# A change to a kernel

A Trainium2 kernel in raw Bass. Each change is traced through the code before it is run; then its result is given, and at the end why.

## The inputs

The reference program's inputs, by name, type and shape:

~~~text
x: float32 [3125, 256]
src: int32 [50000]
dst: int32 [50000]
edge_type_8: int32 [50000]
node_type_4: int32 [3125]
L0_gnn_Wk: float32 [4, 256, 256]
L0_gnn_bk: float32 [4, 256]
L0_gnn_Wq: float32 [4, 256, 256]
L0_gnn_bq: float32 [4, 256]
L0_gnn_Wv: float32 [4, 256, 256]
L0_gnn_bv: float32 [4, 256]
L0_gnn_Wa: float32 [4, 256, 256]
L0_gnn_ba: float32 [4, 256]
L0_gnn_rel_att: float32 [8, 8, 32, 32]
L0_gnn_rel_msg: float32 [8, 8, 32, 32]
L0_gnn_rel_pri: float32 [8, 8]
L0_gnn_skip: float32 [4]
L0_ffn_Wr: float32 [256, 8]
L0_ffn_br: float32 [8]
L0_ffn_ln_g: float32 [8, 256]
L0_ffn_ln_b: float32 [8, 256]
L0_ffn_W1: float32 [8, 256, 1024]
L0_ffn_b1: float32 [8, 1024]
L0_ffn_W2: float32 [8, 1024, 256]
L0_ffn_b2: float32 [8, 256]
L1_gnn_W1: float32 [256, 256]
L1_gnn_b1: float32 [256]
L1_gnn_W2: float32 [256, 256]
L1_gnn_b2: float32 [256]
L1_gnn_W_ih: float32 [768, 256]
L1_gnn_b_ih: float32 [768]
L1_gnn_W_hh: float32 [768, 256]
L1_gnn_b_hh: float32 [768]
L1_ffn_W_gat: float32 [256, 16]
L1_ffn_att_src: float32 [4, 4]
L1_ffn_att_dst: float32 [4, 4]
L1_ffn_b_gat: float32 [16]
L1_ffn_ln_gamma: float32 [16]
L1_ffn_ln_beta: float32 [16]
L1_ffn_W1: float32 [4, 256, 512]
L1_ffn_b1: float32 [4, 512]
L1_ffn_W2: float32 [4, 512, 256]
L1_ffn_b2: float32 [4, 256]
L1_ffn_edge_index: int32 [2, 32768]
~~~

## The kernel

This version passes the check below. Parts that the changes do not touch are left out, as marked.

~~~python
from contextlib import ExitStack, contextmanager
import numpy as np
import concourse.bass as bass
import concourse.mybir as mybir
F32 = mybir.dt.float32
BF16 = mybir.dt.bfloat16
I32 = mybir.dt.int32
U16 = mybir.dt.uint16
ALU = mybir.AluOpType
ACT = mybir.ActivationFunctionType
AX = mybir.AxisListType.X
P = 128
# ... lines 13 to 18 left out
SLOTS = 8
# ... lines 20 to 24 left out
def cdiv(a, b):
    return -(-a // b)
class Chain:
    def __init__(self, eng, sem, base=0):
        self.eng, self.sem, self.base, self.n = eng, sem, base, 0
# ... lines 30 to 44 left out
def led(eng, n, body):
    body(0, True)
    if n > 1:
        with eng.Fori(1, n, 1) as i:
            body(i, False)
def gate(eng, g, sem, value):
    eng.wait_ge(sem, value)
    eng.sem_inc(g.passed[eng.engine], 1)
# ... lines 53 to 62 left out
    used = []
    def sem(name):
        used.append(g.nc.alloc_semaphore(name))
        return used[-1]
    with ExitStack() as scope, g.nc.Block() as block:
        g.shared, g.block, g.scope, outer, g.sem = True, block, scope, g.sem, sem
        yield
    g.shared, g.sem = False, outer
# ... lines 71 to 76 left out
    g.ones = g.sb("ones", [P, 256])
# ... lines 78 to 115 left out
    ctx = g.scope
    def sb(name, shape, dt=F32):
        return ctx.enter_context(nc.sbuf_tensor(f"{tag}_{name}", shape, dt))
# ... lines 119 to 128 left out
    tiles = (digits - 1) // per_tile if per_tile else 1
# ... lines 130 to 137 left out
    loaded = g.sem(f"{tag}_loaded")
# ... lines 139 to 147 left out
    padded = g.sem(f"{tag}_padded")
# ... lines 149 to 219 left out
        ch.step(dve.scalar_tensor_tensor(out=t0[:, :], in0=t1[:, :], scalar=float(out_chunks), in1=t0[:, :],
                                         op0=ALU.mult, op1=ALU.add))
# ... lines 222 to 252 left out
    ctx = g.scope
    at = ctx.enter_context(g.nc.sbuf_tensor(f"{tag}_at", [P, SLOTS], I32))
    what = ctx.enter_context(g.nc.sbuf_tensor(f"{tag}_what", [P, SLOTS], I32))
    staged = g.sem(f"{tag}_staged")
# ... lines 257 to 306 left out
    rows = edges // e.raw_chunks
    assert rows * e.raw_chunks == edges and rows <= P
    ctx = g.scope
    def sb(name):
        return ctx.enter_context(nc.sbuf_tensor(f"{e.tag}_{name}", [P, e.raw_chunks], I32))
    s, d, t = sb("src"), sb("dst"), sb("typ")
    blank = g.sem(f"{e.tag}_blank")
    loaded = g.sem(f"{e.tag}_in")
    chain = g.sem(f"{e.tag}_pack")
# ... lines 316 to 319 left out
        for to, of in ((s, src), (d, dst), (t, etype)):
# ... lines 321 to 339 left out
    ctx = g.scope
    def sb(name):
        return ctx.enter_context(nc.sbuf_tensor(f"{e.tag}_{name}", [P, e.raw_chunks], I32))
    s, d = sb("src"), sb("dst")
    blank = g.sem(f"{e.tag}_blank")
    loaded = g.sem(f"{e.tag}_in")
    looped = g.sem(f"{e.tag}_looped")
    chain = g.sem(f"{e.tag}_pack")
# ... lines 348 to 351 left out
        for to, k in ((s, 0), (d, 1)):
# ... lines 353 to 372 left out
    used = (edges + g.tiles * (P - 1)) // P
# ... lines 374 to 382 left out
    nodes, dim = ins["x"].shape
    g = Program()
    g.shared = False
    g.nc, g.nodes, g.dim, g.tiles = nc, nodes, dim, cdiv(nodes, P)
    with ExitStack() as ctx:
        g.sb = lambda name, shape, dt=F32: ctx.enter_context(nc.sbuf_tensor(name, shape, dt))
        g.sem = lambda name: ctx.enter_context(nc.semaphore(name))
# ... lines 390 to 392 left out
        hgt = make_graph(g, "hgt", ins["src"].shape[0], 400, True)
# ... lines 394 to 408 left out
    ctx = g.scope
    def sb(name):
        return ctx.enter_context(nc.sbuf_tensor(f"{e.tag}_{name}", [P, n], I32))
    w, before, after, dst, t0 = sb("w"), sb("before"), sb("after"), sb("dsts"), sb("dt0")
    far = ctx.enter_context(nc.sbuf_tensor(f"{e.tag}_far", [P, n], F32))
    blank = g.sem(f"{e.tag}_edge_blank")
    loaded = g.sem(f"{e.tag}_edge_loaded")
    chain = g.sem(f"{e.tag}_derive")
# ... lines 417 to 453 left out
    loaded = g.sem("x_loaded")
# ... lines 455 to 467 left out
    tiles = g.tiles
    ctx = g.scope
    def sb(name, shape):
        return ctx.enter_context(nc.sbuf_tensor(f"{tag}_{name}", shape, F32))
# ... lines 472 to 474 left out
    chain = g.sem(f"{tag}_chain")
    var_ready = g.sem(f"{tag}_var_ready")
    std_ready = g.sem(f"{tag}_std_ready")
    done = g.sem(f"{tag}_done")
# ... lines 479 to 490 left out
        ch.step(dve.scalar_tensor_tensor(out=diff[:, :, :], in0=diff[:, :, :], scalar=0.25,
                                         in1=diff[:, :, :], op0=ALU.mult, op1=ALU.mult))
        ch.step(dve.scalar_tensor_tensor(out=var[:, :, :], in0=var[:, :, :], scalar=1.0 / g.dim,
                                         in1=diff[:, :, :], op0=ALU.mult, op1=ALU.add))
# ... lines 495 to 511 left out
    ctx = g.scope
    kind = ctx.enter_context(nc.sbuf_tensor("kind", [P, g.tiles], I32))
    blank, loaded, made = g.sem("kind_blank"), g.sem("kind_loaded"), g.sem("kind_made")
    shape = [P, g.tiles, types]
# ... lines 516 to 535 left out
    types, dim, _ = ins["L0_gnn_Wk"].shape
    rels, heads, dk, _ = ins["L0_gnn_rel_att"].shape
    halves = dim // P
    hh = heads // halves
    wide = 3 * dim
    ctx = g.scope
    def sb(name, shape, dt=F32):
        return ctx.enter_context(nc.sbuf_tensor(f"hp_{name}", shape, dt))
    def psum(name, shape):
        return ctx.enter_context(nc.psum_tensor(f"hp_{name}", shape, F32))
    w = sb("w", [P, types, halves, wide])
    bias = sb("bias", [types, wide])
# ... lines 548 to 565 left out
    steps = 2 * halves * 2
# ... lines 567 to 686 left out
def gather_rows(pool, g, chunks, sources, staged, used, stage_base=0, used_base=0):
# ... lines 688 to 710 left out
    ctx = g.scope
# ... lines 712 to 715 left out
    hot_made, turned, copied, found = (g.sem(f"{tag}_{k}") for k in ("hot_made", "turned", "copied", "found"))
# ... lines 717 to 726 left out
    def copy(act, c, k, first):
        act.wait_ge(turned, c + 1)
        if not (first and k < deep):
            act.wait_ge(found, c + (1 - deep))
        act.copy(hot_t[:, k % deep, :], p_hot[:, k % 2, 0:P]).then_inc(copied, 1)
# ... lines 732 to 747 left out
    ctx = g.scope
# ... lines 749 to 751 left out
    staged, used, scored = g.sem("hs_staged"), g.sem("hs_used"), g.sem("hs_scored")
    got = [g.sem(f"hs_got{b}") for b in range(SLOTS)]
    make_hot, turn, copy, find, found, p_rows = dst_rows(g, "hq", e, q, g.dim)
    loops = e.chunks // SLOTS
# ... lines 756 to 798 left out
def segment_softmax(g, e, att, tiny):
# ... lines 800 to 802 left out
    groups = e.chunks // pieces
    length = groups * P
    tag = f"{e.tag}_sm"
    ctx = g.scope
    def sb(name, shape):
        return ctx.enter_context(nc.sbuf_tensor(f"{tag}_{name}", shape, F32))
    turned = sb("turned", [P, 3, groups, P])
# ... lines 810 to 815 left out
    rows = sb("rows", [1, 2 * P])
# ... lines 817 to 833 left out
    def _(dve):
# ... lines 835 to 847 left out
        def scan_pieces(data0, data1, op0, op1, least, neutral, back):
# ... lines 849 to 867 left out
            of = row_scan[:, :].rearrange("o (h c) -> o h c", h=heads)
# ... lines 869 to 912 left out
    def _(pe):
        def turn_body(i, first):
# ... lines 915 to 917 left out
            for n in range(3):
                mm = pe.transpose(p_turn[:, n, :], stage[:, n, :], g.ident[:, :])
            mm.then_inc(s["turn_done"], 1)
        led(pe, groups, turn_body)
        for r in range(1, rounds + 1):
            back = r % 2 == 0
# ... lines 924 to 938 left out
def hgt_sum(g, e, v_table, att, sums):
# ... lines 940 to 942 left out
    wide = g.dim + 1
    ctx = g.scope
    def sb(name, shape, dt=F32):
        return ctx.enter_context(nc.sbuf_tensor(f"ha_{name}", shape, dt))
# ... lines 947 to 952 left out
    staged, used, hot_made, counted = g.sem("ha_staged"), g.sem("ha_used"), g.sem("ha_hot"), g.sem("ha_counted")
    summed, added, begun = g.sem("ha_summed"), g.sem("ha_added"), g.sem("ha_begun")
# ... lines 955 to 962 left out
    def _(dve):
# ... lines 964 to 966 left out
        def add_batch(c, first):
            at = load_tiles(g, mybir.EngineType.DVE, e, c)
            for b in range(HALF):
# ... lines 970 to 972 left out
                to = sums[:, bass.ds(at[b], 1), :]
# ... lines 974 to 1009 left out
def hgt_update(g, ins, sums, y, type_hot, nodes_x):
    nc = g.nc
    types, dim, _ = ins["L0_gnn_Wa"].shape
    halves = dim // P
    ctx = g.scope
    def sb(name, shape, dt=F32):
        return ctx.enter_context(nc.sbuf_tensor(f"hu_{name}", shape, dt))
    w = sb("w", [P, types, halves, dim])
    bias = sb("bias", [types, dim])
# ... lines 1019 to 1033 left out
    shape = [P, g.tiles, types]
# ... lines 1035 to 1084 left out
    def _(pe):
        pe.wait_ge(s["loaded"], 16 * (types + 2))
        def body(t, first):
# ... lines 1088 to 1098 left out
            for k in range(types):
                for h in range(halves):
                    mm = pe.matmul(p_out[:, 0, 0:dim], xt[:, k * halves + h, :], w[:, k, h, :],
# ... lines 1102 to 1105 left out
def turn_nodes(g, tag, src, turned, weight, bias, product):
    nc = g.nc
    halves = g.dim // P
    n = weight.shape[1] if weight is not None else 0
    ctx = g.scope
    def sb(name, shape):
        return ctx.enter_context(nc.sbuf_tensor(f"{tag}_{name}", shape, F32))
    stage = sb("stage", [P, g.dim])
    now = sb("now", [P, halves, P])
# ... lines 1115 to 1117 left out
    if n:
        w = sb("w", [P, halves, n])
        b_row = sb("b_row", [1, n])
        p_prod = ctx.enter_context(nc.psum_tensor(f"{tag}_p_prod", [P, 1, 512], F32))
# ... lines 1122 to 1162 left out
    def _(pe):
        if n:
            pe.wait_ge(s["loaded"], 32)
        def body(t, first):
# ... lines 1167 to 1172 left out
            for h in range(halves):
                mm = pe.transpose(p_now[:, h, :], stage[:, h * P:(h + 1) * P], g.ident[:, :])
            mm.then_inc(s["turn_done"], 1)
            if n:
# ... lines 1177 to 1180 left out
                for h in range(halves):
                    mm = pe.matmul(p_prod[:, 0, 0:n], now[:, h, :], w[:, h, :], start=False,
# ... lines 1183 to 1186 left out
def top2_gates(g, tag, scores, gates):
    nc = g.nc
    n = scores.shape[2]
    shape = [P, g.tiles, n]
    ctx = g.scope
    def sb(name, width=n):
        return ctx.enter_context(nc.sbuf_tensor(f"{tag}_{name}", [P, g.tiles, width], F32))
    rest, is_top, pick = sb("rest"), sb("is_top"), [sb("pick0"), sb("pick1")]
    top, which = [sb("top0", 1), sb("top1", 1)], sb("which", 1)
    gap, ratio, first_w, second_w = sb("gap", 1), sb("ratio", 1), sb("first_w", 1), sb("second_w", 1)
    chain, gap_ready, ratio_ready = g.sem(f"{tag}_chain"), g.sem(f"{tag}_gap"), g.sem(f"{tag}_ratio")
    block = g.block
    @block.vector
    def _(dve):
        ch = Chain(dve, chain)
        count = g.count_f[:, 0:n].unsqueeze(1).to_broadcast(shape)
        of = scores
        for k in range(2):
# ... lines 1205 to 1212 left out
            if k == 0:
                ch.step(dve.scalar_tensor_tensor(out=rest[:, :, :], in0=pick[0][:, :, :], scalar=-BIG,
                                                 in1=scores[:, :, :], op0=ALU.mult, op1=ALU.add))
                of = rest
# ... lines 1217 to 1230 left out
def experts(g, tag, turned, gates, nodes_x, w1, b1, w2, b2, ln_g, ln_b):
    nc = g.nc
    count, dim, hidden = w1.shape
    halves, parts = dim // P, hidden // P
    span = 5
    groups = g.tiles // span
    wide = span * P
    cut = wide // 2
    assert groups * span == g.tiles and count % 2 == 0
    ctx = g.scope
    def sb(name, shape):
        return ctx.enter_context(nc.sbuf_tensor(f"{tag}_{name}", shape, F32))
    w1_sb, w2_sb = sb("w1", [P, 2, halves, hidden]), sb("w2", [P, 2, parts, dim])
    b1_sb, b2_sb = sb("b1", [P, 2, parts]), sb("b2", [1, 2, dim])
# ... lines 1245 to 1247 left out
    p_hid = ctx.enter_context(nc.psum_tensor(f"{tag}_p_hid", [P, 2, 2, 512], F32))
    p_out = ctx.enter_context(nc.psum_tensor(f"{tag}_p_out", [P, 2, 512], F32))
    names = ("norm_loaded", "xe_ready", "hid_done", "hid_ready", "out_done", "added")
    s = {k: g.sem(f"{tag}_{k}") for k in names}
    loaded = [g.sem(f"{tag}_loaded{k}") for k in range(2)]
# ... lines 1253 to 1262 left out
    def _(sp):
        if ln_g is not None:
            with nc.allow_non_contiguous_dma("a number per partition"):
# ... lines 1266 to 1268 left out
        def pair(i, first):
            for b in range(2):
                x = i * 2 + b
                if not first:
                    sp.wait_ge(s["added"], x * g.tiles - g.tiles)
# ... lines 1274 to 1278 left out
                with nc.allow_non_contiguous_dma("a number per partition"):
                    sp.dma_start(b1_sb[:, b, :], b1[one].rearrange("o (m p) -> p (o m)", p=P)).then_inc(
                        loaded[b], 16)
                sp.dma_start(b2_sb[:, b, :], b2[one]).then_inc(loaded[b], 16)
        led(sp, count // 2, pair)
    @block.vector
    def _(dve):
        if ln_g is not None:
            dve.wait_ge(s["norm_loaded"], 32)
        def body(n, gr, b, i, first):
            if ln_g is not None:
                if not first:
                    dve.wait_ge(s["hid_done"], n * parts)
                for h in range(halves):
                    at = bass.ds((i * 2 + b) * halves + h, 1)
                    dve.tensor_scalar(xe[:, h, :], turned[:, h, bass.ds(gr * wide, wide)], norm[:, 0, at],
                                      norm[:, 1, at], ALU.mult, ALU.add).then_inc(s["xe_ready"], 1)
            for j in range(span):
                t = gr * span + j
                dve.wait_ge(s["out_done"], n * span + (j + 1))
                if not (first and j == 0):
                    dve.wait_ge(s["added"], n * span + j)
                x_row = nodes_x[:, bass.ds(t, 1), :]
                dve.scalar_tensor_tensor(out=x_row, in0=p_out[:, j % 2:j % 2 + 1, 0:dim],
                                         scalar=gate_flat[:, bass.ds(t * count + (i * 2 + b), 1)],
                                         in1=x_row, op0=ALU.mult, op1=ALU.add).then_inc(s["added"], 1)
        each_group(dve, body)
        dve.wait_ge(s["added"], count * g.tiles)
    @block.scalar
    def _(act):
        def body(n, gr, b, i, first):
            for m in range(parts):
                act.wait_ge(s["hid_done"], n * parts + (m + 1))
                if m == 0 and not first:
                    act.wait_ge(s["out_done"], n * span)
                act.activation(hid[:, m, :].rearrange("p (k c) -> p k c", k=2), p_hid[:, m % 2, :, 0:cut],
                               ACT.Gelu, bias=b1_sb[:, b, m:m + 1]).then_inc(s["hid_ready"], 1)
        each_group(act, body)
    @block.tensor
    def _(pe):
        def body(n, gr, b, i, first):
# ... lines 1320 to 1322 left out
            for m in range(parts):
                if not (first and m < 2):
                    pe.wait_ge(s["hid_ready"], n * parts + (m - 1))
                for k in range(2):
                    for h in range(halves):
                        if ln_g is not None:
                            x = xe[:, h, k * cut:(k + 1) * cut]
                        else:
                            x = turned[:, h, bass.ds(gr * wide + k * cut, cut)]
                        mm = pe.matmul(p_hid[:, m % 2, k, 0:cut], w1_sb[:, b, h, m * P:(m + 1) * P], x,
                                       start=h == 0, stop=h == halves - 1)
                mm.then_inc(s["hid_done"], 1)
            for j in range(span):
                if j == 0:
                    pe.wait_ge(s["hid_ready"], n * parts + parts)
                if not (first and j < 2):
                    pe.wait_ge(s["added"], n * span + max(j - 1, 0))
                out = p_out[:, j % 2, 0:dim]
                pe.matmul(out, g.ones[0:1, 0:P], b2_sb[:, b, :], start=True, stop=False)
                for m in range(parts):
                    mm = pe.matmul(out, hid[:, m, j * P:(j + 1) * P], w2_sb[:, b, m, :], start=False,
                                   stop=m == parts - 1)
# ... lines 1345 to 1351 stand in the diff
    groups = tiles // span
# ... lines 1353 to 1412 stand in the diff
    def _(pe):
        pe.wait_ge(s["loaded"], 16 * 8)
        for r in range(blocks // per_round):
            for h in range(halves):
# ... lines 1417 to 1447 stand in the diff
                c = step * e.chunks + i * SLOTS + b
                if b % HALF == 0:
                    pe.wait_ge(s["hot_made"], step * (2 * loops) + i * 2 + (b // HALF + 1))
                pe.wait_ge(got[b], step * (loops * 16) + i * 16 + 16)
                if not (first and b < 2):
                    pe.wait_ge(s["added"], c - 1)
                for h in range(halves):
# ... lines 1455 to 1531 stand in the diff
            if not first:
                dve.wait_ge(s["added"], c)
            to = message[:, :, bass.ds(tile * P, P)]
            dve.tensor_tensor(to, to, p_msg[:, b, 0:halves * P].rearrange("p (h n) -> p h n", h=halves),
                              ALU.add).then_inc(s["added"], 1)
        def add_batch(i_c, first, step):
            at = load_tiles(g, mybir.EngineType.DVE, e, i_c)
            for b in range(HALF):
                add(i_c + b, at[b], b % 2, first and b == 0, step)
        def sum_edges(i, first, step):
            for h in range(2):
                i_c = i * SLOTS + h * HALF
                if not first:
                    dve.wait_ge(s["used"], step * e.chunks + (i_c - HALF))
# ... lines 1546 to 1581 stand in the diff
    halves = g.dim // P
    ctx = g.scope
    stage = ctx.enter_context(nc.sbuf_tensor(f"{tag}_stage", [P, halves, P], F32))
    p_back = ctx.enter_context(nc.psum_tensor(f"{tag}_p_back", [P, 1, 512], F32))
    staged, turn_done, added = g.sem(f"{tag}_staged"), g.sem(f"{tag}_turn_done"), g.sem(f"{tag}_added")
    block = g.block
    @block.vector
    def _(dve):
        def body(t, first):
            if not first:
                dve.wait_ge(turn_done, t)
            dve.tensor_scalar(stage[:, :, :], turned[:, :, bass.ds(t * P, P)], 1.0, None,
                              ALU.mult).then_inc(staged, 1)
            dve.wait_ge(turn_done, t + 1)
            row = nodes_x[:, bass.ds(t, 1), :]
            dve.tensor_tensor(row, row, p_back[:, :, 0:g.dim], ALU.add).then_inc(added, 1)
        led(dve, g.tiles, body)
        dve.wait_ge(added, g.tiles)
    @block.tensor
    def _(pe):
        def body(t, first):
            pe.wait_ge(staged, t + 1)
            if not first:
                pe.wait_ge(added, t)
            for h in range(halves):
                mm = pe.transpose(p_back[:, 0, h * P:(h + 1) * P], stage[:, h, :], g.ident[:, :])
            mm.then_inc(turn_done, 1)
        led(pe, g.tiles, body)
@phase
def gat_tables(g, ins, feats, src_table, to_row):
    nc = g.nc
    heads, per = ins["L1_ffn_att_src"].shape
    n = heads * per
    ctx = g.scope
    def sb(name, shape):
        return ctx.enter_context(nc.sbuf_tensor(f"gt_{name}", shape, F32))
# ... lines 1618 to 1620 left out
    loaded, chain, stored = g.sem("gt_loaded"), g.sem("gt_chain"), g.sem("gt_stored")
# ... lines 1622 to 1624 left out
    def _(sp):
        for k, v in enumerate((ins["L1_ffn_att_src"], ins["L1_ffn_att_dst"])):
            sp.dma_start(a[:, k, :], v.rearrange("(o h) x -> o (h x)", o=1).to_broadcast([P, n])).then_inc(
                loaded, 16)
        sp.wait_ge(ready, 1)
        sp.dma_start(src_table.rearrange("(t p) d -> p t d", p=P), from_row[:, :, :]).then_inc(stored, 16)
        sp.wait_ge(stored, 16)
    @block.vector
    def _(dve):
        ch = Chain(dve, chain)
        dve.wait_ge(loaded, 32)
        ch.step(dve.tensor_copy(from_row[:, :, 0:n], feats[:, :, :]))
        for k, to in enumerate((from_row[:, :, n:n + heads], to_row[:, :, :])):
            ch.step(dve.tensor_tensor(prod[:, :, :], feats[:, :, :],
                                      a[:, k, :].unsqueeze(1).to_broadcast([P, g.tiles, n]), ALU.mult))
            ch.step(dve.tensor_reduce(to, prod[:, :, :].rearrange("p t (h x) -> p t h x", h=heads), AX,
                                      ALU.add))
        dve.sem_inc(ready, 1)
@phase
def gat_scores(g, e, src_table, to_row, edge_feats, att):
# ... lines 1645 to 1647 left out
    ctx = g.scope
    def sb(name, shape, dt=F32):
        return ctx.enter_context(nc.sbuf_tensor(f"gs_{name}", shape, dt))
    from_rows = sb("from_rows", [P, SLOTS, n + heads])
    from_ids = sb("from_ids", [P, SLOTS], I32)
    both = sb("both", [P, SLOTS, heads])
    staged, used, kept, scored = g.sem("gs_staged"), g.sem("gs_used"), g.sem("gs_kept"), g.sem("gs_scored")
    got_from = [g.sem(f"gs_from{b}") for b in range(SLOTS)]
    make_hot, turn, copy, find, found, p_rows = dst_rows(g, "gd", e, to_row, heads)
    loops = e.chunks // SLOTS
    block = g.block
    @block.gpsimd
    def _(pool):
        led(pool, loops, gather_rows(pool, g, e.chunks, [(e.src_row, from_ids, src_table, from_rows, got_from)],
                                     staged, kept))
    @block.vector
    def _(dve):
        def body(i, first, last):
            for b in range(SLOTS):
# ... lines 1667 to 1672 left out
                dve.tensor_tensor(both[:, b, :], from_rows[:, b, n:n + heads], p_rows[:, b % 2, 0:heads],
                                  ALU.add).then_inc(used, 1)
                if b % HALF == HALF - 1:
                    slots = slice(b + 1 - HALF, b + 1)
                    at = bass.ds(i * SLOTS + (b + 1 - HALF), HALF)
# ... lines 1678 to 1702 left out
def gat_sum(g, e, edge_feats, att, sums):
# ... lines 1704 to 1706 left out
    ctx = g.scope
    hot = ctx.enter_context(nc.sbuf_tensor("gu_hot", [P, SLOTS, P], F32))
    p_sum = ctx.enter_context(nc.psum_tensor("gu_p_sum", [P, SLOTS, 512], F32))
    weighed, hot_made, summed, added = g.sem("gu_weighed"), g.sem("gu_hot_made"), g.sem("gu_summed"), g.sem("gu_added")
    block = g.block
    @block.vector
    def _(dve):
# ... lines 1714 to 1718 left out
        def add_batch(c, h, first):
            at = load_tiles(g, mybir.EngineType.DVE, e, c)
            for b in range(HALF):
# ... lines 1722 to 1724 left out
                to = sums[:, bass.ds(at[b], 1), :]
                bank = h * HALF + b
# ... lines 1727 to 1752 left out
def gat_router(g, ins, sums, scores):
    nc = g.nc
    heads, per = ins["L1_ffn_att_src"].shape
    n = heads * per
    shape = [P, g.tiles, n]
    ctx = g.scope
    def sb(name, s):
        return ctx.enter_context(nc.sbuf_tensor(f"gr_{name}", s, F32))
# ... lines 1761 to 1763 left out
    loaded, chain, var_ready, std_ready = (g.sem(f"gr_{k}") for k in ("loaded", "chain", "var", "std_ready"))
# ... lines 1765 to 1797 left out
def store_nodes(g, nodes_x, out):
    nc = g.nc
    whole = g.nodes // P
    stored = g.sem("out_stored")
    block = g.block
    @block.sync
    def _(sp):
        sp.dma_start(out[0:whole * P, :].rearrange("(t p) d -> p t d", p=P), nodes_x[:, 0:whole, :]).then_inc(
            stored, 16)
        sp.dma_start(out[whole * P:g.nodes, :], nodes_x[0:g.nodes - whole * P, whole, :]).then_inc(stored, 16)
        sp.wait_ge(stored, 32)
def build_rest(g, ins, out, hgt, gat):
    nc = g.nc
    padded = g.tiles * P
    halves = g.dim // P
    rels, heads = ins["L0_gnn_rel_pri"].shape
    types = ins["L0_gnn_skip"].shape[0]
    def table(name, shape):
        return nc.dram_tensor(name, shape, F32).ap()
    k_table, v_table = table("k_table", [rels * padded, g.dim]), table("v_table", [rels * padded, g.dim])
    h_table = table("h_table", [padded, g.dim])
    n_gat = ins["L1_ffn_W_gat"].shape[1]
    gat_heads = ins["L1_ffn_att_src"].shape[0]
    src_table = table("src_table", [padded, n_gat + gat_heads])
    node_shape = [P, g.tiles, g.dim]
    x = g.sb("nodes", node_shape)
    def scoped(own, name, shape):
        return own.enter_context(nc.sbuf_tensor(name, shape, F32))
    edge_memory(g, hgt)
    edge_memory(g, gat)
    with ExitStack() as own:
        for e in (hgt, gat):
            e.packed, e.words, e.place = (
                own.enter_context(nc.sbuf_tensor(f"{e.tag}_{name}", [P, e.raw_chunks], I32))
# ... lines 1832 to 1835 left out
        with together(g):
            load_nodes(g, ins["x"], x)
            load_types(g, ins["node_type_4"], type_hot)
            pack_typed(g, hgt, ins["src"], ins["dst"], ins["edge_type_8"])
            pack_looped(g, gat, ins["L1_ffn_edge_index"])
        rank_edges(g, hgt, 0)
        with together(g):
            scatter_edges(g, hgt, 0)
            rank_edges(g, gat, 0)
            layernorm(g, "ln0", x, y)
        with together(g):
            scatter_edges(g, gat, 0)
            rank_edges(g, hgt, 1)
        with together(g):
            scatter_edges(g, hgt, 1)
# ... lines 1851 to 1854 left out
        derive_edges(g, hgt)
        att = scoped(own, "att0", [P, hgt.chunks, heads])
        hgt_scores(g, hgt, q, k_table, att)
        segment_softmax(g, hgt, att, 0.0)
        sums = scoped(own, "sums0", [P, g.tiles, g.dim + 1])
        hgt_sum(g, hgt, v_table, att, sums)
        hgt_update(g, ins, sums, y, type_hot, x)
    with ExitStack() as own:
        count = ins["L0_ffn_Wr"].shape[1]
        gates = scoped(own, "gates0", [P, g.tiles, count])
        turned = scoped(own, "turned0", [P, halves, padded])
        with ExitStack() as inner:
            y = scoped(inner, "y1", node_shape)
            logits = scoped(inner, "logits0", [P, g.tiles, count])
            layernorm(g, "ln1", x, y)
            turn_nodes(g, "ro", y, None, ins["L0_ffn_Wr"], ins["L0_ffn_br"], logits)
            top2_gates(g, "g0", logits, gates)
            layernorm(g, "ln2", y, y)
            turn_nodes(g, "t0", y, turned, None, None, None)
        experts(g, "e0", turned, gates, x, ins["L0_ffn_W1"], ins["L0_ffn_b1"], ins["L0_ffn_W2"], ins["L0_ffn_b2"],
                ins["L0_ffn_ln_g"], ins["L0_ffn_ln_b"])
    with ExitStack() as own:
        state = scoped(own, "state", [P, halves, padded])
        with ExitStack() as inner:
# ... lines 1879 to 1885 stand in the diff
        turned = scoped(own, "turned1", [P, halves, padded])
        count = ins["L1_ffn_W1"].shape[0]
        gates = scoped(own, "gates1", [P, g.tiles, count])
        to_row = scoped(own, "to_row", [P, g.tiles, gat_heads])
        with ExitStack() as inner:
            y = scoped(inner, "y3", node_shape)
            feats = scoped(inner, "feats", [P, g.tiles, n_gat])
            layernorm(g, "ln4", x, y)
            turn_nodes(g, "t2", y, turned, ins["L1_ffn_W_gat"], None, feats)
            gat_tables(g, ins, feats, src_table, to_row)
        with ExitStack() as inner:
            att = scoped(inner, "att1", [P, gat.chunks, gat_heads])
            edge_feats = scoped(inner, "edge_feats", [P, gat.chunks, n_gat])
            sums = scoped(inner, "sums1", [P, g.tiles, n_gat])
            scores = scoped(inner, "scores", [P, g.tiles, count])
            gat_scores(g, gat, src_table, to_row, edge_feats, att)
            segment_softmax(g, gat, att, 1e-16)
            gat_sum(g, gat, edge_feats, att, sums)
            gat_router(g, ins, sums, scores)
            top2_gates(g, "g1", scores, gates)
        experts(g, "e1", turned, gates, x, ins["L1_ffn_W1"], ins["L1_ffn_b1"], ins["L1_ffn_W2"], ins["L1_ffn_b2"], None, None)
    store_nodes(g, x, out)
_INS = ['x', 'src', 'dst', 'edge_type_8', 'node_type_4', 'L0_gnn_Wk', 'L0_gnn_bk', 'L0_gnn_Wq', 'L0_gnn_bq',
        'L0_gnn_Wv', 'L0_gnn_bv', 'L0_gnn_Wa', 'L0_gnn_ba', 'L0_gnn_rel_att', 'L0_gnn_rel_msg', 'L0_gnn_rel_pri',
        'L0_gnn_skip', 'L0_ffn_Wr', 'L0_ffn_br', 'L0_ffn_ln_g', 'L0_ffn_ln_b', 'L0_ffn_W1', 'L0_ffn_b1',
        'L0_ffn_W2', 'L0_ffn_b2', 'L1_gnn_W1', 'L1_gnn_b1', 'L1_gnn_W2', 'L1_gnn_b2', 'L1_gnn_W_ih',
# ... lines 1912 to 1915 left out
def kernel(**inputs):
# ... lines 1917 to 1921 left out
    arrays, ins, outs = {}, {}, []
    for name in _INS:
        a = _np.ascontiguousarray(inputs[name])
        arrays[f"in_{name}_dram"] = a
        ins[name] = nc.dram_tensor(f"in_{name}_dram", a.shape, _mybir.dt.from_np(a.dtype), kind="ExternalInput").ap()
    for i, (shape, dtype) in enumerate(_OUTS):
        dt = _mybir.dt.from_np(_np.dtype(dtype))
        outs.append(nc.dram_tensor(f"out_{i}_dram", shape, dt, kind="ExternalOutput").ap())
    build(nc, ins, outs[0])
# ... lines 1931 to 1933 left out
~~~

## The check

Each version is built for the chip and then run in the instruction-level simulator with its race detector on. The run must end, and the outputs must be finite and agree with the reference within bounds. A version can fail by a data race, a semaphore race, a deadlock, NaN or inf, wrong values, a read of memory that it has not written, or a refusal by the build. The simulator fills memory that was never written with NaN and refuses most reads of bytes that still belong to an earlier tile.

## Change 1, to the kernel above

~~~diff
--- before.py
+++ after.py
@@ -1345,7 +1345,7 @@
                 mm.then_inc(s["out_done"], 1)
         each_group(pe, body)
 @phase
-def gated_graph(g, ins, e, state, steps, h_table):
+def gated_graph(g, ins, e, state, steps, h_table, nodes_x, x_saved):
     nc = g.nc
     dim, halves, tiles = g.dim, g.dim // P, g.tiles
     span = 5
@@ -1353,60 +1353,78 @@
     wide = span * P
     cut = wide // 2
     ends = 2 * groups
+    units = ends * halves
+    outs = 3 * halves
+    part = 400
+    parts = tiles * P // part
     loops = e.chunks // SLOTS
+    extra = loops - parts * outs
+    assert parts * part == tiles * P and extra >= 0
     mats = ((ins["L1_gnn_W1"], 1), (ins["L1_gnn_W2"], 1), (ins["L1_gnn_W_ih"], 3), (ins["L1_gnn_W_hh"], 3))
     blocks = sum(m for _, m in mats) * halves
     W1, W2, WI, WH = 0, dim, 2 * dim, 5 * dim
     ctx = g.scope
     def sb(name, shape, dt=F32):
         return ctx.enter_context(nc.sbuf_tensor(f"gg_{name}", shape, dt))
-    def psum(name, shape):
-        return ctx.enter_context(nc.psum_tensor(f"gg_{name}", shape, F32))
-    plain = sb("plain", [P, blocks, dim])
     w = sb("w", [P, halves, blocks * P])
     b1 = sb("b1", [P, halves])
-    b2 = sb("b2", [1, dim])
-    b_in, b_state = sb("b_in", [P, 3 * halves]), sb("b_state", [P, 3 * halves])
-    b_both = sb("b_both", [P, 3 * halves])
-    message = sb("message", [P, halves, tiles * P])
-    rows = sb("rows", [P, SLOTS, dim])
+    b2 = sb("b2", [P, dim])
+    b_in, b_state = sb("b_in", [P, outs]), sb("b_state", [P, outs])
+    b_both = sb("b_both", [P, outs])
+    from_state = sb("from_state", [P, outs, tiles * P])
     row_ids = sb("row_ids", [P, SLOTS], I32)
     hot = sb("hot", [P, SLOTS, P])
-    mid = sb("mid", [P, halves, wide])
-    h_out = sb("h_out", [P, span, dim])
-    gate_r, gate_z = sb("gate_r", [P, halves, cut]), sb("gate_z", [P, halves, cut])
-    fresh, move = sb("fresh", [P, halves, cut]), sb("move", [P, halves, cut])
-    p_big = psum("p_big", [P, 4, 512])
-    p_h = psum("p_h", [P, 2, 512])
-    p_msg = psum("p_msg", [P, 2, 512])
-    names = ("loaded", "turned", "turn_read", "summed_bias", "mid_done", "mid_ready", "h_done", "h_ready",
-             "h_stored", "staged", "used", "hot_made", "summed", "added", "cleared", "gru_done", "gates_made",
-             "reset_made", "fresh_made", "chain", "updated", "new_made")
+    mid = sb("mid", [P, 2, halves, wide])
+    shared = sb("shared", [P, 2 * span, dim])
+    rows = shared[:, 0:SLOTS, :]
+    gates = sb("gates", [P, 2, 2, cut])
+    fresh, move = sb("fresh", [P, 2, cut]), sb("move", [P, 2, cut])
+    p_all = ctx.enter_context(nc.psum_tensor("gg_p_all", [P, 6, 512], F32))
+    p_msg = ctx.enter_context(nc.psum_tensor("gg_p_msg", [P, 2, 512], F32))
+    in_x = nodes_x[:, :, :].rearrange("p t d -> p (t d)")
+    message = in_x.rearrange("p (h n) -> p h n", h=halves)
+    plain = nodes_x[:, 0:blocks, :]
+    names = ("saved", "loaded", "turned", "turn_read", "summed_bias", "mid_done", "mid_ready", "h_done", "h_ready",
+             "staged", "used", "hot_made", "added", "cleared", "state_done", "state_ready", "gru_done",
+             "gates_summed", "gates_made", "reset_made", "fresh_made", "chain", "updated", "restored")
     s = {k: g.sem(f"gg_{k}") for k in names}
     got = [g.sem(f"gg_got{b}") for b in range(SLOTS)]
+    stored = [g.sem(f"gg_stored{b}") for b in range(2)]
+    stores = [16 * cdiv(groups, 2), 16 * (groups // 2)]
     per_round = 4
     block = g.block
     @block.sync
     def _(sp):
+        sp.dma_start(x_saved.rearrange("(t p) d -> p t d", p=P), nodes_x[:, :, :]).then_inc(s["saved"], 16)
+        sp.wait_ge(s["saved"], 16)
         at = 0
-        for m, parts in mats:
-            sp.dma_start(plain[:, at:at + parts * halves, :], m.rearrange("(o p) i -> p o i", p=P)).then_inc(
+        for m, n in mats:
+            sp.dma_start(plain[:, at:at + n * halves, :], m.rearrange("(o p) i -> p o i", p=P)).then_inc(
                 s["loaded"], 16)
-            at += parts * halves
+            at += n * halves
         with nc.allow_non_contiguous_dma("a number per partition"):
             for to, of in ((b1, ins["L1_gnn_b1"]), (b_in, ins["L1_gnn_b_ih"]), (b_state, ins["L1_gnn_b_hh"])):
                 sp.dma_start(to[:, :], of.rearrange("(o p) -> p o", p=P)).then_inc(s["loaded"], 16)
-        sp.dma_start(b2[:, :], ins["L1_gnn_b2"].rearrange("(o n) -> o n", o=1)).then_inc(s["loaded"], 16)
+        sp.dma_start(b2[:, :], ins["L1_gnn_b2"].rearrange("(o n) -> o n", o=1).to_broadcast([P, dim])).then_inc(
+            s["loaded"], 16)
         with sp.Fori(0, steps, 1) as step:
-            with sp.Fori(0, groups, 1) as gr:
-                sp.wait_ge(s["h_ready"], step * tiles + gr * span + span)
-                sp.dma_start(h_table.rearrange("(n p) d -> p n d", p=P)[:, bass.ds(gr * span, span), :],
-                             h_out[:, :, :]).then_inc(s["h_stored"], 16)
-        sp.wait_ge(s["h_stored"], steps * groups * 16)
+            for gr in range(groups):
+                sp.wait_ge(s["h_ready"], step * tiles + (gr + 1) * span)
+                sp.dma_start(h_table.rearrange("(n p) d -> p n d", p=P)[:, gr * span:(gr + 1) * span, :],
+                             shared[:, gr % 2 * span:(gr % 2 + 1) * span, :]).then_inc(stored[gr % 2], 16)
+        for b in range(2):
+            sp.wait_ge(stored[b], steps * stores[b])
+        sp.wait_ge(s["updated"], steps * units + units)
+        sp.dma_start(nodes_x[:, :, :], x_saved.rearrange("(t p) d -> p t d", p=P)).then_inc(s["restored"], 16)
+        sp.wait_ge(s["restored"], 16)
     @block.gpsimd
     def _(pool):
+        pool.wait_ge(s["turn_read"], blocks // per_round * halves)
         with pool.Fori(0, steps, 1) as step:
-            gate(pool, g, s["h_stored"], step * (groups * 16) + groups * 16)
+            gate(pool, g, s["updated"], step * units + units)
+            pool.memset(in_x, 0.0).then_inc(s["cleared"], 1)
+            for b in range(2):
+                gate(pool, g, stored[b], step * stores[b] + stores[b])
             led(pool, loops, gather_rows(pool, g, e.chunks, [(e.src_row, row_ids, h_table, rows, got)],
                                          s["staged"], s["used"], step * (2 * loops), step * e.chunks))
     @block.tensor
@@ -1417,31 +1435,30 @@
                 if r or h:
                     pe.wait_ge(s["turn_read"], r * halves + h)
                 for k in range(per_round):
-                    mm = pe.transpose(p_big[:, 0, k * P:(k + 1) * P],
+                    mm = pe.transpose(p_all[:, 0, k * P:(k + 1) * P],
                                       plain[:, r * per_round + k, h * P:(h + 1) * P], g.ident[:, :])
                 mm.then_inc(s["turned"], 1)
         pe.wait_ge(s["turn_read"], blocks // per_round * halves)
-        def mid_out(m):
-            return p_big[:, 2 * m:2 * m + 2, 0:cut]
-        def nodes_to_h(gr, first, step):
-            n = step * groups + gr
+        def to_mid(gr, step):
+            pe.wait_ge(s["updated"], step * units + (2 * gr + 2) * halves)
             for m in range(halves):
-                if not first:
-                    pe.wait_ge(s["mid_ready"], (n - 1) * halves + (m + 1))
+                if gr:
+                    pe.wait_ge(s["mid_ready"], step * (groups * halves) + ((gr - 1) * halves + m + 1))
                 for k in range(2):
+                    at = gr * wide + k * cut
                     for h in range(halves):
-                        mm = pe.matmul(p_big[:, 2 * m + k, 0:cut], w[:, h, W1 + m * P:W1 + (m + 1) * P],
-                                       state[:, h, bass.ds(gr * wide + k * cut, cut)], start=h == 0,
-                                       stop=h == halves - 1)
+                        mm = pe.matmul(p_all[:, 2 * m + k, 0:cut], w[:, h, W1 + m * P:W1 + (m + 1) * P],
+                                       state[:, h, at:at + cut], start=h == 0, stop=h == halves - 1)
                 mm.then_inc(s["mid_done"], 1)
-            pe.wait_ge(s["mid_ready"], n * halves + halves)
+        def to_h(gr, step):
+            pe.wait_ge(s["mid_ready"], step * (groups * halves) + (gr + 1) * halves)
             for j in range(span):
-                if not (first and j < 2):
-                    pe.wait_ge(s["h_ready"], n * span + max(j - 1, 0))
-                pe.matmul(p_h[:, j % 2, 0:dim], g.ones[0:1, 0:P], b2[:, :], start=True, stop=False)
+                n = gr * span + j
+                if n >= 2:
+                    pe.wait_ge(s["h_ready"], step * tiles + (n - 1))
                 for h in range(halves):
-                    mm = pe.matmul(p_h[:, j % 2, 0:dim], mid[:, h, j * P:(j + 1) * P],
-                                   w[:, h, W2:W2 + dim], start=False, stop=h == halves - 1)
+                    mm = pe.matmul(p_all[:, 4 + n % 2, 0:dim], mid[:, gr % 2, h, j * P:(j + 1) * P],
+                                   w[:, h, W2:W2 + dim], start=h == 0, stop=h == halves - 1)
                 mm.then_inc(s["h_done"], 1)
         def sum_edges(i, first, step):
             for b in range(SLOTS):
@@ -1455,77 +1472,89 @@
                     mm = pe.matmul(p_msg[:, b % 2, h * P:(h + 1) * P], rows[:, b, h * P:(h + 1) * P],
                                    hot[:, b, :], start=True, stop=True)
                 mm.then_inc(s["used"], 1)
+        def of_state(n, m, first, step):
+            if not first:
+                pe.wait_ge(s["state_ready"], step * (parts * outs) + n * outs + (m + 1 - outs))
+            for h in range(halves):
+                mm = pe.matmul(p_all[:, m, 0:part], w[:, h, WH + m * P:WH + (m + 1) * P],
+                               state[:, h, bass.ds(n * part, part)], start=h == 0, stop=h == halves - 1)
+            mm.then_inc(s["state_done"], 1)
         def gru(n, first, step):
-            q = step * ends + n
-            now = bass.ds(n * cut, cut)
             for k in range(halves):
-                if not (first and k == 0):
-                    pe.wait_ge(s["gates_made"], (q * halves + k) * 2)
-                    pe.wait_ge(s["reset_made"], (q * halves + k) * 2)
-                for bank, col, both in ((0, 0, True), (1, dim, True)):
+                if not first:
+                    pe.wait_ge(s["reset_made"], step * (2 * units) + n * (2 * halves) + (2 * k - 1))
+                for i in range(3):
+                    col = WI + i * dim + k * P
                     for h in range(halves):
-                        pe.matmul(p_big[:, bank, 0:cut], w[:, h, WI + col + k * P:WI + col + (k + 1) * P],
-                                  message[:, h, now], start=h == 0, stop=False)
-                    for h in range(halves):
-                        pe.matmul(p_big[:, bank, 0:cut], w[:, h, WH + col + k * P:WH + col + (k + 1) * P],
-                                  state[:, h, now], start=False, stop=h == halves - 1)
-                col = 2 * dim + k * P
-                for bank, of, first_col in ((2, message, WI), (3, state, WH)):
-                    for h in range(halves):
-                        mm = pe.matmul(p_big[:, bank, 0:cut], w[:, h, first_col + col:first_col + col + P],
-                                       of[:, h, now], start=h == 0, stop=h == halves - 1)
+                        mm = pe.matmul(p_all[:, 3 * k + i, 0:cut], w[:, h, col:col + P],
+                                       message[:, h, bass.ds(n * cut, cut)], start=h == 0, stop=h == halves - 1)
                 mm.then_inc(s["gru_done"], 1)
         with pe.Fori(0, steps, 1) as step:
-            pe.wait_ge(s["updated"], step * (ends * halves) + 1)
-            led(pe, groups, lambda gr, first: nodes_to_h(gr, first, step))
-            led(pe, loops, lambda i, first: sum_edges(i, first, step))
+            pe.wait_ge(s["reset_made"], step * (2 * units) + 1)
+            to_mid(0, step)
+            for gr in range(groups):
+                if gr + 1 < groups:
+                    to_mid(gr + 1, step)
+                to_h(gr, step)
+            pe.wait_ge(s["h_ready"], step * tiles + tiles)
+            def beside(n, first):
+                for m in range(outs):
+                    of_state(n, m, first, step)
+                    sum_edges(n * outs + m, first and m == 0, step)
+            led(pe, parts, beside)
+            if extra:
+                with pe.Fori(0, extra, 1) as i:
+                    sum_edges(i + parts * outs, False, step)
             pe.wait_ge(s["added"], step * e.chunks + e.chunks)
+            pe.wait_ge(s["state_ready"], step * (parts * outs) + parts * outs)
             led(pe, ends, lambda n, first: gru(n, first, step))
     @block.scalar
     def _(act):
         for r in range(blocks // per_round):
             for h in range(halves):
                 act.wait_ge(s["turned"], r * halves + h + 1)
-                act.copy(w[:, h, r * per_round * P:(r + 1) * per_round * P], p_big[:, 0, :]).then_inc(
+                act.copy(w[:, h, r * per_round * P:(r + 1) * per_round * P], p_all[:, 0, :]).then_inc(
                     s["turn_read"], 1)
-        act.wait_ge(s["summed_bias"], 1)
-        def nodes_to_h(gr, first, step):
-            n = step * groups + gr
-            for m in range(halves):
-                act.wait_ge(s["mid_done"], n * halves + (m + 1))
-                if not first and m == 0:
-                    act.wait_ge(s["h_done"], n * span)
-                act.activation(mid[:, m, :].rearrange("p (k c) -> p k c", k=2),
-                               p_big[:, 2 * m:2 * m + 2, 0:cut], ACT.Relu, bias=b1[:, m:m + 1]).then_inc(
-                    s["mid_ready"], 1)
+        act.wait_ge(s["summed_bias"], 2)
+        def keep_state(n, m, step):
+            act.wait_ge(s["state_done"], step * (parts * outs) + n * outs + (m + 1))
+            act.activation(from_state[:, m, bass.ds(n * part, part)], p_all[:, m, 0:part], ACT.Identity,
+                           bias=b_both[:, m:m + 1]).then_inc(s["state_ready"], 1)
+        def make_gates(n, k, step):
+            act.wait_ge(s["gates_summed"], step * units + n * halves + (k + 1))
+            act.activation(gates[:, k, :, :], gates[:, k, :, :], ACT.Sigmoid).then_inc(s["gates_made"], 1)
+        def make_fresh(n, k, back, step):
+            act.wait_ge(s["reset_made"], step * (2 * units) + n * (2 * halves) + (2 * k + 3 - 2 * back))
+            k = (k - back) % halves
+            act.activation(fresh[:, k, :], move[:, k, :], ACT.Tanh,
+                           bias=b_in[:, 2 * halves + k:2 * halves + k + 1]).then_inc(s["fresh_made"], 1)
         def gru(n, first, step):
-            q = step * ends + n
             for k in range(halves):
-                act.wait_ge(s["gru_done"], q * halves + (k + 1))
-                if not first and k == 0:
-                    act.wait_ge(s["updated"], step * (ends * halves) + (n * halves + 1))
-                act.activation(gate_r[:, k, :], p_big[:, 0, 0:cut], ACT.Sigmoid,
-                               bias=b_both[:, k:k + 1]).then_inc(s["gates_made"], 1)
-                act.activation(gate_z[:, k, :], p_big[:, 1, 0:cut], ACT.Sigmoid,
-                               bias=b_both[:, halves + k:halves + k + 1]).then_inc(s["gates_made"], 1)
-                act.wait_ge(s["reset_made"], (q * halves + k) * 2 + 2)
-                act.activation(fresh[:, k, :], move[:, k, :], ACT.Tanh,
-                               bias=b_in[:, 2 * halves + k:2 * halves + k + 1]).then_inc(s["fresh_made"], 1)
+                make_gates(n, k, step)
+                if not (first and k == 0):
+                    make_fresh(n, k, 1, step)
         with act.Fori(0, steps, 1) as step:
-            led(act, groups, lambda gr, first: nodes_to_h(gr, first, step))
+            for gr in range(groups):
+                for m in range(halves):
+                    act.wait_ge(s["mid_done"], step * (groups * halves) + (gr * halves + m + 1))
+                    if gr >= 2 and m == 0:
+                        act.wait_ge(s["h_done"], step * tiles + (gr - 1) * span)
+                    act.activation(mid[:, gr % 2, m, :].rearrange("p (k c) -> p k c", k=2),
+                                   p_all[:, 2 * m:2 * m + 2, 0:cut], ACT.Relu, bias=b1[:, m:m + 1]).then_inc(
+                        s["mid_ready"], 1)
+            with act.Fori(0, parts, 1) as n:
+                for m in range(outs):
+                    keep_state(n, m, step)
             led(act, ends, lambda n, first: gru(n, first, step))
+            make_fresh(ends - 1, halves - 1, 0, step)
     @block.vector
     def _(dve):
         dve.wait_ge(s["loaded"], 16 * 8)
-        dve.tensor_tensor(b_both[:, :], b_in[:, :], b_state[:, :], ALU.add).then_inc(s["summed_bias"], 1)
-        dve.sem_inc(s["updated"], 1)
-        def nodes_to_h(gr, first, step):
-            n = step * groups + gr
-            if not first:
-                dve.wait_ge(s["h_stored"], n * 16)
-            for j in range(span):
-                dve.wait_ge(s["h_done"], n * span + (j + 1))
-                dve.tensor_copy(h_out[:, j, :], p_h[:, j % 2, 0:dim]).then_inc(s["h_ready"], 1)
+        rz, n_part = slice(0, 2 * halves), slice(2 * halves, outs)
+        dve.tensor_tensor(b_both[:, rz], b_in[:, rz], b_state[:, rz], ALU.add).then_inc(s["summed_bias"], 1)
+        dve.tensor_scalar(b_both[:, n_part], b_state[:, n_part], 1.0, None, ALU.mult).then_inc(s["summed_bias"], 1)
+        dve.sem_inc(s["updated"], units)
+        dve.sem_inc(s["reset_made"], 1)
         def add(i_c, tile, b, first, step):
             c = step * e.chunks + i_c
             dve.wait_ge(s["used"], c + 1)
@@ -1546,36 +1575,55 @@
                 batch_hot(dve, g, e, i_c, hot[:, h * HALF:(h + 1) * HALF, :]).then_inc(s["hot_made"], 1)
                 if not (first and h == 0):
                     add_batch(i_c - HALF, first and h == 1, step)
+        def sum_gates(n, k, step):
+            dve.wait_ge(s["gru_done"], step * units + n * halves + (k + 1))
+            both = from_state[:, 0:2 * halves, :].rearrange("p (i k) n -> p k i n", k=halves)
+            dve.tensor_tensor(gates[:, k, :, :], p_all[:, 3 * k:3 * k + 2, 0:cut],
+                              both[:, k, :, bass.ds(n * cut, cut)], ALU.add).then_inc(s["gates_summed"], 1)
+        def reset(n, k, step):
+            dve.wait_ge(s["gates_made"], step * units + n * halves + (k + 1))
+            to = move[:, k:k + 1, :]
+            dve.tensor_tensor(to, gates[:, k:k + 1, 0, :],
+                              from_state[:, 2 * halves + k:2 * halves + k + 1, bass.ds(n * cut, cut)],
+                              ALU.mult).then_inc(s["reset_made"], 1)
+            dve.wait_ge(s["reset_made"], step * (2 * units) + n * (2 * halves) + (2 * k + 2))
+            dve.tensor_tensor(to, to, p_all[:, 3 * k + 2:3 * k + 3, 0:cut], ALU.add).then_inc(s["reset_made"], 1)
+        def update(n, k, step):
+            done = step * (2 * units) + n * (2 * halves) + 2 * k
+            old = state[:, k, bass.ds(n * cut, cut)]
+            dve.wait_ge(s["fresh_made"], step * units + n * halves + (k + 1))
+            dve.tensor_tensor(move[:, k, :], old, fresh[:, k, :], ALU.subtract).then_inc(s["chain"], 1)
+            dve.wait_ge(s["chain"], done + 1)
+            dve.tensor_tensor(move[:, k, :], move[:, k, :], gates[:, k, 1, :], ALU.mult).then_inc(s["chain"], 1)
+            dve.wait_ge(s["chain"], done + 2)
+            dve.tensor_tensor(old, fresh[:, k, :], move[:, k, :], ALU.add).then_inc(s["updated"], 1)
         def gru(n, first, step):
-            q = step * ends + n
-            now = bass.ds(n * cut, cut)
-            per = 4
             for k in range(halves):
-                dve.wait_ge(s["gates_made"], (q * halves + k) * 2 + 2)
-                dve.scalar_tensor_tensor(out=move[:, k, :], in0=p_big[:, 3, 0:cut],
-                                         scalar=b_state[:, 2 * halves + k:2 * halves + k + 1],
-                                         in1=gate_r[:, k, :], op0=ALU.add, op1=ALU.mult).then_inc(
-                    s["reset_made"], 1)
-                dve.wait_ge(s["reset_made"], (q * halves + k) * 2 + 1)
-                dve.tensor_tensor(move[:, k, :], move[:, k, :], p_big[:, 2, 0:cut], ALU.add).then_inc(
-                    s["reset_made"], 1)
-            dve.wait_ge(s["fresh_made"], q * halves + halves)
-            old = state[:, :, now]
-            dve.tensor_tensor(move[:, :, :], old, fresh[:, :, :], ALU.subtract).then_inc(s["chain"], 1)
-            dve.wait_ge(s["chain"], q * 2 + 1)
-            dve.tensor_tensor(move[:, :, :], move[:, :, :], gate_z[:, :, :], ALU.mult).then_inc(s["chain"], 1)
-            dve.wait_ge(s["chain"], q * 2 + 2)
-            dve.tensor_tensor(old, fresh[:, :, :], move[:, :, :], ALU.add).then_inc(s["updated"], halves)
+                if not first:
+                    update(n - 1, k, step)
+                sum_gates(n, k, step)
+                if k:
+                    reset(n, k - 1, step)
+                elif not first:
+                    reset(n - 1, halves - 1, step)
         with dve.Fori(0, steps, 1) as step:
-            led(dve, groups, lambda gr, first: nodes_to_h(gr, first, step))
-            dve.wait_ge(s["h_done"], step * tiles + tiles)
-            dve.memset(message[:, :, :], 0.0).then_inc(s["cleared"], 1)
+            for n in range(tiles):
+                gr = n // span
+                if n % span == 0 and gr >= 2:
+                    dve.wait_ge(stored[gr % 2], step * stores[gr % 2] + gr // 2 * 16)
+                dve.wait_ge(s["h_done"], step * tiles + (n + 1))
+                dve.tensor_tensor(shared[:, n % (2 * span), :], p_all[:, 4 + n % 2, 0:dim], b2[:, :],
+                                  ALU.add).then_inc(s["h_ready"], 1)
             dve.wait_ge(s["cleared"], step + 1)
             led(dve, loops, lambda i, first: sum_edges(i, first, step))
             add_batch(e.chunks - HALF, False, step)
             dve.wait_ge(s["added"], step * e.chunks + e.chunks)
+            dve.wait_ge(s["state_ready"], step * (parts * outs) + parts * outs)
             led(dve, ends, lambda n, first: gru(n, first, step))
-        dve.wait_ge(s["updated"], steps * ends * halves + 1)
+            reset(ends - 1, halves - 1, step)
+            for k in range(halves):
+                update(ends - 1, k, step)
+        dve.wait_ge(s["updated"], steps * units + units)
 @phase
 def add_turned(g, tag, turned, nodes_x):
     nc = g.nc
@@ -1879,7 +1927,7 @@
             y = scoped(inner, "y2", node_shape)
             layernorm(g, "ln3", x, y)
             turn_nodes(g, "t1", y, state, None, None, None)
-        gated_graph(g, ins, hgt, state, 6, h_table)
+        gated_graph(g, ins, hgt, state, 6, h_table, x, table("x_saved", [padded, g.dim]))
         add_turned(g, "at", state, x)
     derive_edges(g, gat)
     with ExitStack() as own:
~~~

### Trace

1. The diff, in order.
 - Signature: `gated_graph` gains `nodes_x` and `x_saved`.
 - Sizes: adds `units`, `outs`, `part = 400`, `parts` and `extra`.
 - SBUF: `plain` and `message` become views of `nodes_x`; `rows` is a view of `shared`; `from_state` is new; `mid` is doubled; `gates` replaces two tiles; `b2` is broadcast.
 - PSUM: `p_all` has 6 banks and `p_msg` has 2.
 - SP: saves x, loads, stores on `stored[0..1]`, restores x.
 - Pool: memset of `in_x`, then three gates.
 - PE: `to_mid`, `to_h`, `of_state` beside `sum_edges`, a shorter `gru`.
 - ACT: `keep_state`, `make_gates`, `make_fresh`.
 - DVE: bias add in the h loop, `sum_gates`, `reset`, `update`.
 - Caller: passes `x` and a new DRAM table.

2. Sizes. `ones` [P, 256], two halves and the assert on 400 fit dim 256 and 25 tiles: groups 5, cut 320, ends 10, units 20, outs 6, parts 8. `blocks` is 16, so `plain` takes 16 of 25 tiles. `message` is 6400 floats as 2 x 3200, which matches. PSUM is 6+2 = 8 banks; 320, 400 and 256 fp32 columns each fit in 512. `extra >= 0` needs at least 48 loops. The chunk count stands on a line left out, though 400 or more chunks give at least 50 loops.

3. Space. Replaced tiles: 16384+25600+8192+5120+5120+5120+5120 = 70656 bytes. New ones: 76800+10240+10240+5120+5120 = 107520. With `w` 16384, `hot` 4096, `b2` 1024, nodes 25600 and state 25600, that is 180224 of about 212992 bytes. Edge memory is on lines left out; 32 KiB remains for it and the small constants. The total cannot be completed, but no printed line exceeds it.

4. Does the alias of nodes, plain and message lose x? SP waits `saved` 16 before the matrix loads. PE waits `loaded` 128 (4+3+1 DMAs). Pool waits `turn_read` 8, so every transpose has read `plain`. It then gates on `updated` 20, met by `dve.sem_inc(s["updated"], units)`. The memset increments `cleared`, and DVE waits `cleared` step+1 before adding edges. In step 1 the gate is 40 = 20 initial + 20 updates; each update follows `gru_done` through gates, reset and fresh, so PE has finished with message. The restore waits 6*20+20 = 140, the final value. Every use is ordered.

5. Can `shared` be overwritten while a store reads it? `stores` is [48, 32]. n=10 waits stored[0] at 48*step+16, n=15 waits stored[1] at 32*step+16, n=20 waits stored[0] at 48*step+32. SP issues store gr=2 only at `h_ready` 15, after n=10 passed its wait. So two stores never share a semaphore in flight, the hazard the Trainium skill's DMA page describes. Pool waits both full totals before gathers land in slots 0..7. The next step's n=0 comes after every `added`, hence after all gathers, their PE reads and the stores. Closed.

6. PE step start. `reset_made` gets one initial increment and 40 per step; the wait `step*40+1` means all resets of the prior step, so all six banks are read. `to_mid(gr)` waits `updated` 20*step+4*(gr+1). During step s-1 the count runs 20s to 20s+20, so 20s+4 means ends 0 and 1, exactly columns 0..639. gr=4 needs all 20. The remaining DVE updates need only ACT, so this cannot form a cycle.

7. Mid and h. to_mid(1) waits `mid_ready` 1 and 2 for banks 0-1 and 2-3. Mid slot gr%2 is rewritten for gr=2 after `h_done` 5, and for gr=4 after 15. Bank 4+n%2 waits `h_ready` n-1, the read of n-2. The DVE add has one PSUM input and `b2` on all 128 partitions. PE order is to_mid(0), to_mid(1), to_h(0); ACT can serve each in turn.

8. `of_state`. Before it PE waits all 25 `h_ready`, so banks 4-5 are free; `mid_ready` 10 freed banks 0-3. At n=0 six different banks are used; at n=1 bank m waits `state_ready` m+1; at n=7, m=5 it waits 42. The total is 48. ACT writes `from_state` only after PE passed the reset wait, so old reads are over. `sum_edges` index n*6+m runs 0..47 and the extra loop follows from 48; `first` holds only at index 0.

9. Layout. Columns WH+m*P give r0, r1, z0, z1, n0, n1. `(i k)` with k=2 selects rows k and 2+k against banks 3k and 3k+1, each [P,2,320]. The r and z bias is the sum; the n bias is `b_state` inside the reset product, and `b_in` is in Tanh. This is the old arithmetic regrouped.

10. GRU counts. After reset(n,k) the count is 40s+4n+2k+3. PE for (n,k) waits 4n+2k-1, reset(n-1,k). ACT with back=1 waits 4n+2k+1: for k=1 reset(n,0), for k=0 reset(n-1,1); the final one waits 41. In-reset wait 2k+2 is the first product plus the initial one. Chain waits `done`+1 and +2 match two increments per update in (n,k) order.

11. Deadlock by hand: sum_gates(0,0), sum_gates(0,1), reset(0,0) at count 3, which frees fresh(0,0) and PE (1,0). Then come update(0,0), sum_gates(1,0), reset(0,1) at 5, then make_gates(1,0) and fresh(0,1), then update(0,1). The tail is reset(9,1), update(9,0), update(9,1): fresh(9,0) needs 39, fresh(9,1) needs 41. It ends.

12. Removed wait: ACT used to wait `updated` before refilling the gates and `fresh`. Can fresh(n,k) overwrite data that update(n-1,k) still reads? It waits reset(n,k), which DVE issues after that update. The skill's PSUM page states ScalarE/VectorE queues are strict FIFO, and its VectorE page warns only about same-engine read-after-write; the pipe empties before a next op starts. reset(n,0) rewriting `move` stands on gates_made(n,0), behind a later DVE op than the update. State writes follow all `state_ready`, and `gru` no longer reads state. The reads are over before the writes.

13. Weighing: no count or shape disagrees. What remains uncertain is unseen edge memory and the strictness of the check about DVE order. The riskiest new access is ACT writing `fresh[:, k, :]` without the `updated` wait, closed by `act.wait_ge(s["reset_made"], ...)` behind in-order DVE work. The forecast is a pass.

Verdict before the run: it passes the check (chance of passing: 77 in 100).

### Result

The version passed the check.

## Why change 1 passed

A near version failed with a semaphore race:

~~~text
SemaphoreRace: SP (I-7277) increments semaphore 113:gg_h_stored from 16 to 32 and is not ordered after DVE (I-8901)'s wait for it >= 16, which can be met by SP (I-7273) (incremented it to 16) and also by this update: on hardware the wait may pass after either.
~~~

From that version to this one:

~~~diff
--- before.py
+++ after.py
@@ -1386,8 +1386,10 @@
     plain = nodes_x[:, 0:blocks, :]
     names = ("saved", "loaded", "turned", "turn_read", "summed_bias", "mid_done", "mid_ready", "h_done", "h_ready",
-             "h_stored", "staged", "used", "hot_made", "added", "cleared", "state_done", "state_ready", "gru_done",
+             "staged", "used", "hot_made", "added", "cleared", "state_done", "state_ready", "gru_done",
              "gates_summed", "gates_made", "reset_made", "fresh_made", "chain", "updated", "restored")
     s = {k: g.sem(f"gg_{k}") for k in names}
     got = [g.sem(f"gg_got{b}") for b in range(SLOTS)]
+    stored = [g.sem(f"gg_stored{b}") for b in range(2)]
+    stores = [16 * cdiv(groups, 2), 16 * (groups // 2)]
     per_round = 4
     block = g.block
@@ -1410,6 +1412,7 @@
                 sp.wait_ge(s["h_ready"], step * tiles + (gr + 1) * span)
                 sp.dma_start(h_table.rearrange("(n p) d -> p n d", p=P)[:, gr * span:(gr + 1) * span, :],
-                             shared[:, gr % 2 * span:(gr % 2 + 1) * span, :]).then_inc(s["h_stored"], 16)
-        sp.wait_ge(s["h_stored"], steps * groups * 16)
+                             shared[:, gr % 2 * span:(gr % 2 + 1) * span, :]).then_inc(stored[gr % 2], 16)
+        for b in range(2):
+            sp.wait_ge(stored[b], steps * stores[b])
         sp.wait_ge(s["updated"], steps * units + units)
         sp.dma_start(nodes_x[:, :, :], x_saved.rearrange("(t p) d -> p t d", p=P)).then_inc(s["restored"], 16)
@@ -1421,5 +1424,6 @@
             gate(pool, g, s["updated"], step * units + units)
             pool.memset(in_x, 0.0).then_inc(s["cleared"], 1)
-            gate(pool, g, s["h_stored"], step * (groups * 16) + groups * 16)
+            for b in range(2):
+                gate(pool, g, stored[b], step * stores[b] + stores[b])
             led(pool, loops, gather_rows(pool, g, e.chunks, [(e.src_row, row_ids, h_table, rows, got)],
                                          s["staged"], s["used"], step * (2 * loops), step * e.chunks))
@@ -1607,5 +1611,5 @@
                 gr = n // span
                 if n % span == 0 and gr >= 2:
-                    dve.wait_ge(s["h_stored"], step * (groups * 16) + (gr - 1) * 16)
+                    dve.wait_ge(stored[gr % 2], step * stores[gr % 2] + gr // 2 * 16)
                 dve.wait_ge(s["h_done"], step * tiles + (n + 1))
                 dve.tensor_tensor(shared[:, n % (2 * span), :], p_all[:, 4 + n % 2, 0:dim], b2[:, :],
~~~

The change could most easily have broken at the reuse of `shared`, whose two five-tile halves are filled by DVE while SP's stores drain them. With `groups` 5, DVE refills half 0 at n = 10.

In the near version that wait is `h_stored` >= 16 at step 0. SP's second store also increments `h_stored` and needs only `h_ready` 10, which DVE has already given, so both stores can be in flight. The message says exactly this: an increment "from 16 to 32" is not ordered after the DVE wait for 16. It gives instruction ids without loop indices, but the values settle the pair: the only DVE wait on `h_stored` for 16 is the one at n = 10 of step 0, and the increments to 16 and to 32 are stores 0 and 1.

The passing version uses `.then_inc(stored[gr % 2], 16)` and `dve.wait_ge(stored[gr % 2], ... + gr // 2 * 16)`. The next increment of `stored[0]` is store 2. It needs `h_ready` 15, which DVE reaches only after n = 10 has passed its wait. Across steps, Pool gates both totals before the gathers.

The deciding rule comes from the message and from the Trainium skill's DMA page: engine completions of two DMAs in flight on one semaphore can fill each other's count.

The trace in hindsight. The forecast was right, and step 5 decided it: its waits recount as `stored[0]` 16, `stored[1]` 16 and `stored[0]` 32 at n = 10, 15 and 20, per step base. Step 12 is false in "the pipe empties before a next op starts": the VectorE page says a next op that is not held starts earlier. It is also false in "warns only about same-engine read-after-write": that page also warns of a hang with two SBUF inputs in different quadrants. Step 1 is false in "memset of `in_x`, then three gates": Pool gates on `updated` before the memset and on the two `stored` semaphores after it, as steps 4 and 5 have it. The pass settles the checker's view of `fresh`, not the chip's. It also settles the space left open in step 3 and `extra >= 0` in step 2. Step 2 inferred 25 tiles and 400 or more chunks, and step 3 rested on left-out edge memory.

To carry over. When DMA stores from a double buffer overlap, check for each slot wait whether the other slot's store increments the same semaphore and is ordered neither after that wait nor after the increments that the wait counts.
